# A change to a kernel

A Trainium2 kernel in raw Bass. Each change is traced through the code before it is run; then its result is given, and at the end why.

## The inputs

From the reference program:

~~~python
kernel_name = 'mk_conv_preact_d2_conv_nchw64_07db83'
~~~

The reference program's inputs, by name, type and shape:

~~~text
x: float32 [4, 64, 256, 256]
L0_conv_w_in: float32 [510, 64]
L0_conv_w_dw: float32 [170, 1, 3, 3]
L0_conv_fft_weight: float32 [170, 1, 1, 8, 5]
L0_conv_w_out: float32 [64, 170]
L1_conv_ln1_g: float32 [2, 64]
L1_conv_ln1_b: float32 [2, 64]
L1_conv_lam_re: float32 [2, 64]
L1_conv_lam_im: float32 [2, 64]
L1_conv_B_re: float32 [2, 64, 64]
L1_conv_B_im: float32 [2, 64, 64]
L1_conv_C_re: float32 [2, 64, 128]
L1_conv_C_im: float32 [2, 64, 128]
L1_conv_D: float32 [2, 64]
L1_conv_log_step: float32 [2, 64]
L1_conv_ln2_g: float32 [2, 64]
L1_conv_ln2_b: float32 [2, 64]
L1_conv_ff_enc: float32 [2, 64, 64]
L1_conv_ff_dec: float32 [2, 64, 64]
L1_conv_fusion_w: float32 [64, 128]
L1_conv_fusion_b: float32 [64]
~~~

## The kernel

This version passes the check below. Parts that the changes do not touch are left out, as marked.

~~~python
import concourse.bass as bass
from concourse import mybir
import numpy as np
F32 = mybir.dt.float32
F32R = mybir.dt.float32r
I32 = mybir.dt.int32
ALU = mybir.AluOpType
ACT = mybir.ActivationFunctionType
C, H, W, HID = 64, 256, 256, 170
PX = H * W
NS = 64
T = 8
NG = 16
HL = HID - 128
EPS = 1e-5
NT = 64
# ... lines 17 to 19 left out
NW = 8
W_CONV, W_U, W_G42, W_GATE, W_FR, NWP = 0, 640, 746, 852, 980, 1150
SEMAPHORES = (
# ... lines 23 to 30 stand in the diff
    "kD", "kC", "kTo", "fi_in0", "fi_in1", "fl_in0", "fl_in1", "fq0", "yd", "y", "gl", "x2", "cc", "sr", "w", "tw", "va", "se", "tb",
    "rsb", "bd", "n2", "scanb", "tnb", "tq", "tx", "X1", "X", "av0", "av1", "avs0", "avs1", "ah0", "ah1", "ost", "finv", "finh", "il",
)
class Chain:
    def __init__(self, e, sem):
        self.e, self.sem, self.n = e, sem, 0
# ... lines 37 to 40 left out
def constants():
    k = {}
    basis, sel = [], []
    y, x = np.meshgrid(np.arange(8), np.arange(8), indexing="ij")
    seen = set()
    for kx in range(5):
        for ky in range(8):
            if kx in (0, 4):
# ... lines 49 to 52 left out
                row = np.zeros(40)
# ... lines 54 to 56 left out
            else:
                row = np.zeros(40)
                row[ky * 5 + kx] = 1.0
                alone = False
            ph = 2 * np.pi * (ky * y + kx * x) / 8
            for f in (np.cos,) if alone else (np.cos, np.sin):
                v = f(ph).reshape(64)
                basis.append(v / np.linalg.norm(v))
                sel.append(row)
    R = np.array(basis)
# ... lines 67 to 73 stand in the diff
    k["k_ctr"] = (p[:, None] // 64 == p[None, :] // 64) * ((p[:, None] == p[None, :]) - 1.0 / 64)
    e = np.zeros((128, 4, 32))
    b = np.zeros((4, 32, 4, 4, 128))
    mask = np.zeros((4, 32, 1))
# ... lines 78 to 85 left out
    k["k_E"] = np.concatenate([e.reshape(128, 128), mask.reshape(128, 1), np.kron(np.eye(4), np.ones((32, 1)))], 1)
    k["k_Bc"] = np.concatenate([b.sum(3).reshape(128, 512), np.roll(b.sum(3), 64, 3).reshape(128, 512)], 1)
    k["k_id"] = 1.0 * (p[:, None] % 64 == np.arange(64)[None, :])
    return {n: np.ascontiguousarray(v, dtype=np.float32) for n, v in k.items()}
def build(nc, a, NB):
    offset = [(nc.sbuf_base + 31) // 32 * 32]
    def at(name, shape, dt=F32):
        n = int(np.prod(shape[1:])) * 4
        t = nc.alloc_sbuf_tensor_at(name, shape, dt, offset=offset[0])
        offset[0] += (n + 31) // 32 * 32
        assert offset[0] <= nc.sbuf_usable_end, (name, offset[0])
        return t
# ... lines 98 to 102 left out
    x1h_d = dram("x1h_d", [NB, 2, C, H, 128])
    x1v_d = dram("x1v_d", [NB, 16, 2, C, 2, 128, 8])
    fx_d = dram("fx_d", [NB, 2, NG, 128, 2048])
    fl_d = dram("fl_d", [NB, 2, NG, 128, 2048])
    acc_d = dram("acc_d", [NB, 16, 2, C, 2, 128, 8])
# ... lines 108 to 117 left out
    bias = at("bias", [128, 1])
    g1 = at("g1", [128, 2])
    gn, ga = at("gn", [128, 12]), at("ga", [128, 12])
    pm1 = at("pm1", [128, 128])
    vb, nm = gn[:, 2:3], ga[:, 3:4]
    base = offset[0]
    LW = at("LW", [128, 1819])
    base0 = offset[0]
    cv128 = LW[:, W_CONV:W_U].rearrange("p (a b) -> p a b", a=5)
    Wt, woA, wo42 = LW[:, NWP:1490], LW[:, 1490:1554], LW[0:106, 1554:1682]
    ctr, wd = LW[:, 1682:1810], LW[:, 1810:1819]
    CC = at("CC", [128, 2, 4224])
    off_p = offset[0]
# ... lines 131 to 152 left out
    wdw = at("wdw", [128, 9, HID])
    winT = at("winT", [128, 3 * HID])
    fwT = at("fwT", [40, HID])
    woT = at("woT", [HL, 64])
    sel = at("sel", [40, 128])
# ... lines 158 to 170 left out
    off_s = offset[0]
    offset[0] = off_p
    gin = [[at(f"gin{i}", [128, 2048]) for i in range(2)]]
# ... lines 174 to 190 stand in the diff
    F128 = [at(f"F128{i}", [128, 2, 512]) for i in range(2)]
    F42 = [at(f"F42{i}", [106, 512]) for i in range(2)]
    FP42 = [[at(f"FQ{i}{p}", [106, 512], F32R) for p in range(2)] for i in range(2)]
    WO = [at(f"WO{i}", [106, 128], F32R) for i in range(2)]
    xo = [at(f"xo{i}", [128, 2048]) for i in range(2)]
    x1h = [t[0:64, :].rearrange("c (p r w) -> c p r w", p=2, r=8) for t in xo]
    x1v = [t[64:128, :].rearrange("c (k p v h w) -> c k p v h w", k=16, p=2, v=2, h=4) for t in xo]
# ... lines 198 to 200 left out
    offset[0] = base
    S = [at(f"S{i}", [128, 8194]) for i in range(2)]
# ... lines 203 to 207 left out
    base1 = offset[0]
# ... lines 209 to 213 left out
    offset[0] += 2048
    off_f = offset[0]
    fx = [at(f"fx{i}", [128, 4, 512]) for i in range(2)]
    fp = [[at(f"fp{i}{p}", [128, 4, 512], F32R) for p in range(2)] for i in range(2)]
    off_t = offset[0]
    tt = at("tt", [128, 4, 512])
    Y = [at(f"Y{i}", [128, 2, 512]) for i in range(2)]
    off_e = offset[0]
    offset[0] = base1
# ... lines 223 to 229 left out
    fi, fq = fx[::-1], fp[::-1]
    assert offset[0] <= off_f
    assert offset[0] <= off_t
    offset[0] = off_t
    NW = 8
    tW = at("tW", [128, NW, 512])
    assert offset[0] >= off_e
    off_v = offset[0]
    av = [at(f"av{i}", [128, 2, 128, 8]) for i in range(2)]
# ... lines 239 to 245 stand in the diff
    def meeting(e, k, working=True):
        if working:
# ... lines 248 to 251 left out
    def setup_sp(e):
        for dst, src in [
                (sel[:], a["k_sel"]), (pm1[:], a["k_pm1"]), (C2[:], a["C2"]),
                (ctr, a["k_ctr"]), (En[:], a["k_E"]), (Bc0[:], a["k_Bc"]), (idn[:], a["k_id"]),
                (par[:], a["par"]), (Bt[:], a["Bt"]), (BB[:], a["BB"]), (Ct[:], a["Ct"]), (Dv[:], a["Dv"]),
                (wdw[:], a["wdw"]), (wd, a["wd42"]), (winT[:], a["winT"]), (fwT[:], a["fwT"]), (woT[:], a["woT"][128:HID, :]),
                (woT0[:], a["woT"][0:128, :]), (enc[:], a["enc"]), (decT[:], a["decT"]), (wfT[:], a["wfT"]),
                (fb[:], a["fb"]), (g2[:], a["g2"]), (b2[:], a["b2"]), (g1[:], a["g1"]), (b1[:], a["b1"])]:
            e.dma_start(dst, src).then_inc(sem["ld"], 16)
# ... lines 261 to 265 left out
        for i, c in enumerate((slice(0, 2048), slice(2048, 4096))):
# ... lines 267 to 272 left out
        e.wait_ge(sem["LW"], 1)
        e.wait_ge(sem["LWp"], 1)
        e.dma_start(lw_d, LW[:]).then_inc(sem["kst"], 16)
        e.wait_ge(sem["kst"], 16 * STORES)
    def setup_dve(e, own):
# ... lines 278 to 347 left out
        P = [(pw[:, i, 0, :], pw[:, i, 1, :]) for i in range(9)]
# ... lines 349 to 398 left out
        while m < 512:
            A, B = [tm[:, j, :].rearrange("p (d m) -> p d m", d=2)[:, :, 0:m] for j in range(2)]
# ... lines 401 to 487 left out
        told(e.tensor_copy(Wt[:, HID:2 * HID], ps[5][:, 0:HID]), "LW", 1)
    def setup_pool(e, own):
        def copy(o, v):
            own(e.tensor_scalar(o, v, 1.0, None, ALU.mult))
        e.wait_ge(sem["ld"], 16 * LOADS)
        e.memset(LW[:, 0:1682], 0.0).then_inc(sem["LW0"], 1)
# ... lines 494 to 497 left out
        for j, hf, tap in taps:
            own(e.tensor_tensor(cv128[hf, j, :], winT[hf, HID:HID + 128], wdw[hf, tap, 0:128], ALU.mult))
        for hf, c in ((lo, W_U), (hi, W_U + 64)):
            copy(LW[hf, c:c + HL], winT[hf, HID + 128:2 * HID])
        for hf, c in ((lo, W_G42), (hi, W_G42 + 64)):
# ... lines 503 to 518 left out
    def setup_pe(e):
        e.wait_ge(sem["ld"], 16 * LOADS)
        e.matmul(ps[5][:, 0:HID], sel[:], fwT[:], start=True, stop=True).then_inc(sem["wt"], 1)
        for dr in range(2):
# ... lines 523 to 525 left out
            for lag in range(-7, 8):
                bank, col = divmod((lag + 7) * 64, 512)
# ... lines 528 to 560 left out
    def gn1_sp(e, b, k):
        if k >= 2:
            e.wait_ge(sem["gn1b"], 16 * b + k - 1)
        for h in range(2):
            src = a["x"][b, :, 128 * h + 8 * k:128 * h + 8 * k + 8, :].rearrange("c h w -> c (h w)")
            e.dma_start(gin[b > 0][k % 2][64 * h:64 * h + 64, :], src).then_inc(sem[f"gin{k % 2}"], 16)
    def gn1_dve(e, b, t):
        k, j = divmod(t, 4)
        if j == 0:
            e.wait_ge(sem[f"gin{k % 2}"], 32 * (8 * b + k // 2 + 1))
        ins = e.bn_stats(st1[b > 0][:, t, :], gin[b > 0][k % 2][:, 512 * j:512 * j + 512])
# ... lines 572 to 596 left out
        e.wait_ge(sem["gnx"], n + 1)
    def gn_act(e, n, g):
# ... lines 599 to 604 stand in the diff
        e.wait_ge(sem[f"sth{st % 2}"], 32 * (16 * b + st // 2 + 1))
    def stv_there(e, b, st):
# ... lines 607 to 609 left out
    def load_h_rows(e, b, t):
        if t >= NT:
            return
        e.wait_ge(sem["p2"], NT * b + t + 1)
        if t >= 2:
            e.wait_ge(sem["gate42"], NT * b + t - 1)
        for p in range(2):
            e.dma_start(HH[t % 2][64 * p:64 * p + 64, :, :].bitcast(F32),
                        PP[t % 2][0:64, :, 130 * p:130 * p + 1170].bitcast(F32)).then_inc(sem[f"h{t % 2}"], 16)
    def load_raw(e, b, st):
        lo, hi = (1 if st == 0 else 0), (9 if st == 31 else 10)
# ... lines 621 to 644 stand in the diff
            gn1_sp(e, b + 1, 0)
        load_h_rows(e, b, 3)
        for st in range(32):
            if b and st == 1:
                store_rows(e, b - 1, NG - 1)
            if b + 1 < NB and st % 2 == 0 and st < 30:
# ... lines 651 to 656 stand in the diff
                load_raw(e, b, st + 3)
            for p in range(2):
                e.dma_start(x1h_d[b, p, :, 8 * st:8 * st + 8, :], x1h[st % 2][:, p, :, :]).then_inc(sem[f"sth{st % 2}"], 16)
            if st == 31:
                e.wait_ge(sem["x1va"], b + 1)
                e.wait_ge(sem["x1vp"], b + 1)
            else:
                e.wait_ge(sem["x1v"], 31 * b + st + 1)
            for p in range(2):
                for v in range(2):
                    e.dma_start(x1v_d[b, :, p, :, v, 4 * st:4 * st + 4, :].rearrange("k c h w -> c k h w"),
                                x1v[st % 2][:, :, p, v, :, :]).then_inc(sem[f"stv{st % 2}"], 16)
            load_h_rows(e, b, 2 * st + 5)
        for st in (30, 31):
            sth_there(e, b, st)
# ... lines 672 to 700 stand in the diff
            m = xr[t % 2][:, :, 64 * i:64 * i + 64]
            for p in range(2):
                ins = e.matmul(ps[i][:], w(p, W_GATE, 128), m, start=(p == 0), stop=(p == 1))
            ins.then_inc(sem["gate"], 1)
        def conv(t, i, blocks):
            if t >= NT:
                return
            if blocks[0] == 0:
                if i == 0:
                    e.wait_ge(sem["p2"], NT * b + t + 1)
                if t:
                    e.wait_ge(sem["fu"], 2 * (NT * b + t - 1) + i + 1)
            col = 64 * i
            if blocks[0] == 2 or i and blocks[0] == 0:
                h_there(e, b, t)
            for j in blocks:
                if j == 4:
                    if i == 0:
                        e.wait_ge(sem["xr"], NT * b + t + 1)
                    m = xr[t % 2][:, :, 64 * i:64 * i + 64]
                    for p in range(2):
                        e.matmul(ps[2 + i][:], w(p, W_CONV + 512, 128), m, start=False, stop=False)
                    continue
                for pw_, px in PARTS:
                    u, v = P[t % 2][px], Hh[t % 2][px]
                    m = (u[:, 0:8, col:col + 64], u[:, 2:10, col + 1:col + 65], v[:, 0:8, col + 2:col + 66],
                         v[:, 1:9, col:col + 64])[j]
                    e.matmul(ps[2 + i][:], w(pw_, W_CONV + 128 * j, 128), m,
                             start=(j == 0 and pw_ == 0 and px == 0), stop=False)
        def pointwise(t, k):
# ... lines 731 to 734 left out
            if t:
                if k < 2:
                    e.wait_ge(sem["ge"], 2 * (NT * b + t - 1) + k + 1)
                else:
                    e.wait_ge(sem["ge42"], NT * b + t)
# ... lines 740 to 742 left out
            ins.then_inc(sem["um"], 1)
        def gate42(t):
            e.wait_ge(sem["uc"], 3 * (NT * b + t) + 3)
            for pw_, px in PARTS:
                ins = e.matmul(ps[5][0:106, :], w(pw_, W_G42, 106), Hh[t % 2][px][:, 1:8:2, 1:129],
                               start=(pw_ == 0 and px == 0), stop=(pw_ == 1))
# ... lines 749 to 772 stand in the diff
            if t < 0:
                return
# ... lines 775 to 851 stand in the diff
                e.wait_ge(sem["fu"], 2 * (NT * b + t - 2) + i + 1)
            e.activation(G[t % 2][:, i, :], ps[i][:], ACT.Gelu).then_inc(sem["ge"], 1)
        def ge42(t):
            e.wait_ge(sem["gate42"], NT * b + t + 1)
            if t >= 2:
                e.wait_ge(sem["fu42"], NT * b + t - 1)
            e.activation(G42[t % 2][:], ps[5][0:106, :], ACT.Gelu).then_inc(sem["ge42"], 1)
        def fh42(t):
            if t < 0:
                return
            e.wait_ge(sem["fu42"], NT * b + t + 1)
            if t >= 2:
                e.wait_ge(sem["wout"], NT * b + t - 1)
            e.activation(FP42[t % 2][0][:], F42[t % 2][:], ACT.Copy).then_inc(sem["fh42"], 1)
        def uc(t, k):
            if t >= NT:
                return
            e.wait_ge(sem["um"], 3 * (NT * b + t) + k + 1)
            if t >= 2 and k == 0:
                e.wait_ge(sem["tap"], 9 * (NT * b + t - 1))
            e.activation(U[t % 2][:, 3 * k:3 * k + 3, :].rearrange("c r w -> c (r w)"), ps[(0, 1, 5)[k]][0:106, 0:390],
                         ACT.Copy).then_inc(sem["uc"], 1)
        def columns(st):
            e.wait_ge(sem["x1"], NT * b + 2 * st + 2)
            if st >= 2:
                stv_there(e, b, st - 2)
            for ph in range(2):
                for pw_ in range(2):
# ... lines 880 to 903 stand in the diff
                ins = e.activation(xr[t % 2][hf], src, ACT.Copy)
            ins.then_inc(sem["xr"], 1)
        if not b:
            wp1(e, b)
# ... lines 908 to 942 stand in the diff
        stv_there(e, b, 29)
        for ph, pw_ in ((0, 0), (0, 1), (1, 0)):
            dst, src = to_columns(31, ph, pw_)
            ins = e.activation(dst, src, ACT.Copy)
        ins.then_inc(sem["x1va"], 1)
    def to_columns(st, ph, pw_):
        return (x1v[st % 2][:, :, ph, pw_, :, :].rearrange("c k h w -> c h k w"),
                x1h[st % 2][:, pw_, :, :].rearrange("c (h p) (k w) -> c p h k w", p=2, w=8)[:, ph])
    def l0_pool(e, own, b):
        if not b:
            pads(e, own, b)
        e.wait_ge(sem["x1"], NT * (b + 1))
        stv_there(e, b, 29)
        dst, src = to_columns(31, 1, 1)
        e.tensor_scalar(dst, src, 1.0, None, ALU.mult).then_inc(sem["x1vp"], 1)
    def pads(e, own, b):
        mean = ga[:, 8:9]
# ... lines 960 to 963 left out
        for i in range(3):
            for hf, c in ((slice(0, 64), 0), (slice(0, 64), 257), (slice(64, 128), 256), (slice(64, 128), 257)):
                own(e.tensor_scalar(raw[i][hf, :, c], mean[hf].to_broadcast([64, 10]), 1.0, None, ALU.mult))
            if i == 0:
                e.tensor_scalar(raw[0][:, 0, :], mean.to_broadcast([128, 258]), 1.0, None, ALU.mult).then_inc(sem["pad"], 1)
        e.drain().then_inc(sem["pad"], 1)
    def wp1(e, b):
        if b:
            e.wait_ge(sem["lw"], 16 * b)
# ... lines 973 to 983 stand in the diff
            return
        st, dt = divmod(t, 2)
        if dt == 0:
            raw_here(e, b, st)
        if t in (0, 2):
            e.wait_ge(sem["pad"], 2 * b + 1 + t // 2)
        if t == 62:
            e.wait_ge(sem["pad31"], b + 1)
        if t >= 2:
            e.wait_ge(sem["gate42"], NT * b + t - 1)
            h_there(e, b, t - 2)
        e.activation(P[t % 2][0][:], raw[st % 3][:, :, 128 * dt:128 * dt + 130], ACT.Identity, bias=nm).then_inc(sem["p1"], 1)
    def l0_dve(e, own, b):
        def p2(t):
            if t >= NT:
                return
            st, dt = divmod(t, 2)
# ... lines 1001 to 1015 stand in the diff
            if t >= 2 and i == 0:
                e.wait_ge(sem["wout"], NT * b + t - 1)
            e.tensor_tensor(F128[t % 2][:, i, :], ps[2 + i][:], G[t % 2][:, i, :], ALU.mult).then_inc(sem["fu"], 1)
        def depthwise(t, taps):
            if t >= NT:
                return
            o = F42[t % 2][:].rearrange("c (a w) -> c a w", a=4)
            for i in taps:
                y, x = divmod(i, 3)
                u = U[t % 2][:, y:y + 7:2, x:x + 128]
                if i == 0:
                    e.wait_ge(sem["uc"], 3 * (NT * b + t) + 3)
                    ins = e.tensor_scalar(o, u, wd[0:106, 0:1], None, ALU.mult)
                else:
                    e.wait_ge(sem["tap"], 9 * (NT * b + t) + i)
                    ins = e.scalar_tensor_tensor(o, u, wd[0:106, i:i + 1], o, ALU.mult, ALU.add)
                ins.then_inc(sem["tap"], 1)
# ... lines 1033 to 1039 stand in the diff
        def fl42(t):
            if t < 0:
                return
            e.wait_ge(sem["fh42"], NT * b + t + 1)
            if t >= 2:
                e.wait_ge(sem["wout"], NT * b + t - 1)
            e.tensor_tensor(FP42[t % 2][1][:], F42[t % 2][:], FP42[t % 2][0][:].bitcast(F32),
                            ALU.subtract).then_inc(sem["fl42"], 1)
        def x1(t):
            if t < 0:
                return
            st, dt = divmod(t, 2)
            e.wait_ge(sem["wout"], NT * b + t + 1)
            if b and t == 0:
                e.wait_ge(sem["finh"], M * b)
            if st >= 2 and dt == 0:
                sth_there(e, b, st - 2)
# ... lines 1057 to 1063 stand in the diff
        def bn(t):
            st, dt = divmod(t, 2)
            if not dt:
# ... lines 1067 to 1069 left out
            e.wait_ge(sem["x1"], NT * b + 2 * st + 2)
            v = x1h[st % 2][:].rearrange("c p r w -> c (p r w)")
            for j in (0, 1) if dt else (2, 3):
                ins = e.bn_stats(st2[:, 4 * st + j, :], v[:, 512 * j:512 * j + 512])
            if t == NT:
                ins.then_inc(sem["bn2"], 1)
# ... lines 1076 to 1093 stand in the diff
            if t == 60:
# ... lines 1095 to 1101 stand in the diff
                fl42(t)
            if b + 1 < NB and t >= 2:
# ... lines 1104 to 1107 left out
        x1(NT - 1)
# ... lines 1109 to 1118 left out
        if b + 1 < NB:
            gn_aggr(e, 2 * b + 2, 128, st1[1], ga, 16 * (b + 2))
# ... lines 1121 to 1123 left out
    def load_x(e, b, d, g):
# ... lines 1125 to 1127 left out
        for p in range(2):
            for odd in range(2):
                src = (x1v_d[b, g, p ^ odd].rearrange("c v (o h) w -> c v o (h w)", o=2) if d else
                       x1h_d[b, p ^ odd, :, 16 * g:16 * g + 16, :].rearrange("c (v o h) w -> c v o (h w)", v=2, o=2))
                dst = xin[g % 2][64 * p:64 * p + 64, :].rearrange("c (v o k) -> c v o k", v=2, o=2)
                e.dma_start(dst[:, :, odd], src[:, :, odd]).then_inc(sem[f"xin{g % 2}"], 16)
# ... lines 1134 to 1184 left out
    def deviations_b(e, own, f, n, done, value, out):
# ... lines 1186 to 1191 left out
        e.tensor_tensor(RD[:].rearrange("k (q c) -> k q c", q=4), rs[:].unsqueeze(1).to_broadcast([128, 4, 128]),
                        own_q.unsqueeze(2).to_broadcast([128, 4, 128]), ALU.mult).then_inc(sem[out], 1)
# ... lines 1194 to 1284 left out
    def pa_act(e, b, d):
        f = phase(b, d)
        def xcsq(g, i):
# ... lines 1288 to 1297 left out
            e.activation(u, x, ACT.Square, bias=vb).then_inc(sem["sq0"], 1)
            if g >= 2:
                e.wait_ge(sem["nn"], M * f + n - 7)
            e.activation(v, x, ACT.Identity, bias=vb).then_inc(sem["sq"], 1)
        def round_(g, i):
# ... lines 1303 to 1308 left out
            e.activation(piece(fp[g % 2][0], i, d), piece(fx[g % 2], i, d), ACT.Copy).then_inc(sem["f1"], 1)
        def blocks(g):
            if g < 0:
                return
            e.wait_ge(sem["rs"], NG * f + g + 1)
            if g:
                e.wait_ge(sem["bc"], M * f + 4 * g)
            for q in range(4):
                ins = e.activation(RD[:, 128 * q:128 * q + 128], rs[:], ACT.Identity, scale=own_q[:, q:q + 1])
            ins.then_inc(sem["rd"], 1)
        e.wait_ge(sem["vb"], b + 1)
        for g in range(NG + 1):
# ... lines 1321 to 1327 left out
            if g < NG:
# ... lines 1329 to 1331 left out
                e.activation(rs[:], ps[2][:, 0:128], ACT.Sqrt, bias=eps[:]).then_inc(sem["sd"], 1)
# ... lines 1333 to 1415 left out
    def pa_pool(e, b, d):
        f = phase(b, d)
        for g in range(NG):
            if g:
                turn_pool(e, f, g - 1, slice(0, 64), 512 * g + 1, d)
# ... lines 1421 to 1448 left out
    def pb_sp(e, b, d):
        f = phase(b, d)
        def load(n):
# ... lines 1452 to 1455 left out
            e.dma_start(fi[n % 2][:].rearrange("p a b -> p (a b)"), fx_d[b, d, order[n]]).then_inc(sem[f"fi_in{n % 2}"], 16)
        def load_v(n):
            if n >= 2:
                e.wait_ge(sem[f"avs{n % 2}"], 16 * (8 * b + (n - 2) // 2 + 1))
            for p, hf in ((0, slice(64, 128)), (1, slice(0, 64))):
                e.dma_start(av[n % 2][hf].rearrange("c v h w -> c (v h w)"),
                            x1v_d[b, order[n], p].rearrange("c v h w -> c (v h w)")).then_inc(sem[f"av{n % 2}"], 16)
        def load_h(n):
            g = order[n]
            for p in range(2):
                if n >= 2:
                    e.wait_ge(sem["il"], M * b + 4 * (n - 2) + 2 * p + 2)
                for v, hf in ((0, slice(64, 128)), (1, slice(0, 64))):
# ... lines 1469 to 1484 left out
        for n in range(NG + 1 if d else NG + 2):
            if 2 <= n + 2 < NG:
                load(n + 2)
            if n == NG - 1:
                if d:
                    ahead_a(e, b, 0)
                elif b + 1 < NB:
                    ahead_0(e, b + 1)
# ... lines 1493 to 1498 left out
                    load_v(n + 1)
            if not d and n >= 2:
# ... lines 1501 to 1507 stand in the diff
                elif n == NG:
                    for t in range(3):
                        load_h_rows(e, b + 1, t)
# ... lines 1511 to 1532 left out
    def fin_v(e, b, m):
        n, s = divmod(m, 4)
# ... lines 1535 to 1540 left out
    def fin_h(e, b, m):
        n, s = divmod(m, 4)
# ... lines 1543 to 1550 left out
    def interleave(e, b, n, i):
        p, v = divmod(i, 2)
# ... lines 1553 to 1556 left out
        hf = slice(64, 128) if v == 0 else slice(0, 64)
        x = ah[n % 2][hf, p, :].rearrange("c (k h w) -> c h k w", k=16, h=8)
        y = oh[64 * p:64 * p + 64].rearrange("c h (k w v) -> c v h k w", k=16, v=2)[:, v]
        e.activation(y, x, ACT.Identity, bias=bias[hf]).then_inc(sem["il"], 1)
    def pb_pe(e, b, d):
# ... lines 1562 to 1564 left out
        def first(m):
            n, s = divmod(m, 4)
# ... lines 1567 to 1582 left out
        def second(m):
            n, s = divmod(m, 4)
# ... lines 1585 to 1635 left out
    def pb_act(e, b, d):
        f = phase(b, d)
        def part(n, s):
# ... lines 1639 to 1642 left out
            e.activation(fq[n % 2][0][:, s, :], fi[n % 2][:, s, :], ACT.Copy).then_inc(sem["fq0"], 1)
        for m in range(M + 2 if d else M + 9):
            n, s = divmod(m, 4)
            if s == 1 and 1 <= n <= NG:
# ... lines 1647 to 1649 left out
                e.activation(rs[:], ps[4][:, 0:128], ACT.Sqrt, bias=eps[:]).then_inc(sem["se"], 1)
# ... lines 1651 to 1662 left out
            if 1 <= m <= M:
# ... lines 1664 to 1666 left out
                e.activation(sr[:, (m - 1) % 4, :], ps[2][:], ACT.Square, bias=cC[:, d:d + 1]).then_inc(sem["sr"], 1)
# ... lines 1668 to 1756 left out
    def vector(e):
# ... lines 1758 to 1761 left out
        gn_dve(e, own, 0, 128, ga, ps[0], ps[1])
# ... lines 1763 to 1768 left out
    def scalar(e):
# ... lines 1770 to 1772 left out
        gn_act(e, 0, ga)
# ... lines 1774 to 1780 left out
    def tensor(e):
# ... lines 1782 to 1784 left out
        gn_pe(e, 0, 128, ga, ps[0], ps[1])
# ... lines 1786 to 1820 left out
def layout(x, L0_conv_w_in, L0_conv_w_dw, L0_conv_fft_weight, L0_conv_w_out, L1_conv_ln1_g, L1_conv_ln1_b,
# ... lines 1822 to 1824 left out
    cat, A = np.concatenate, np.asarray
    def lanes(v):
        return cat([A(v).T, A(v).T], 0)
    def both(v):
        v = A(v)
        return cat([np.tile(v.reshape(1, 128), (128, 1)), lanes(v)], 1)
# ... lines 1831 to 1836 stand in the diff
    bb = pair(L1_conv_B_re, L1_conv_B_im, (1, 0, 2))
    m["BB"] = cat([bb, bb], 0)
    ct = pair(L1_conv_C_re, L1_conv_C_im, (2, 0, 1))
    m["Ct"] = ct
    m["C2"] = cat([np.stack([ct[0:64, :, j], ct[64:128, :, j]], 2) for j in range(2)], 0)
    m["Dv"], m["g1"], m["b1"] = lanes(L1_conv_D), lanes(L1_conv_ln1_g), lanes(L1_conv_ln1_b)
    m["g2"], m["b2"] = lanes(L1_conv_ln2_g), lanes(L1_conv_ln2_b)
    m["wdw"] = np.tile(A(L0_conv_w_dw).reshape(HID, 9).T[None], (128, 1, 1))
    wd = A(L0_conv_w_dw).reshape(HID, 9)[128:HID]
    gap = np.zeros((64 - HL, 9), wd.dtype)
    m["wd42"] = cat([wd, gap, wd, gap], 0)
    m["winT"] = cat([A(L0_conv_w_in).T] * 2, 0)
    m["fwT"] = A(L0_conv_fft_weight).reshape(HID, 40).T
    m["woT"] = A(L0_conv_w_out).T
    m["enc"] = A(L1_conv_ff_enc).transpose(1, 0, 2)
    m["decT"] = A(L1_conv_ff_dec).transpose(2, 0, 1)
    m["wfT"] = A(L1_conv_fusion_w).reshape(64, 2, 64).transpose(2, 1, 0)
    m["fb"] = np.tile(A(L1_conv_fusion_b).reshape(64, 1), (2, 1))
    m.update(constants())
    return {n: np.ascontiguousarray(v) for n, v in m.items()}
def kernel(**inputs):
# ... lines 1858 to 1863 left out
    a["out"] = nc.dram_tensor("out", [NB, C, H, W], F32, kind="ExternalOutput").ap()
    build(nc, a, NB)
    return run_bass_kernel_spmd(nc, [arrays], core_ids=[0]).results[0]["out"]
~~~

## The check

Each version is built for the chip and then run in the instruction-level simulator with its race detector on. The run must end, and the outputs must be finite and agree with the reference within bounds. A version can fail by a data race, a semaphore race, a deadlock, NaN or inf, wrong values, a read of memory that it has not written, or a refusal by the build. The simulator fills memory that was never written with NaN and refuses most reads of bytes that still belong to an earlier tile.

## Change 1, to the kernel above

~~~diff
--- before.py
+++ after.py
@@ -23,8 +23,8 @@
     "ld", "chain_dve", "chain_pool", "eps", "angle", "sine", "BP", "tab", "TB", "parts", "wt", "lags", "gall", "e1", "E1",
     "wu", "Wbd", "wwc", "biasp", "cB", "cBp", "cD", "cDp", "LW0", "LWp", "LW", "kst", "met",
     "gin0", "gin1", "gn1b", "gnm", "gnM", "gnv", "gnV", "gne", "gnS", "gnx",
-    "lw", "rt", "raw0", "raw1", "raw2", "sth0", "sth1", "stv0", "stv1", "pad", "pad31", "wp0", "wp", "p1", "p2", "h0", "h1", "um", "uc", "tap", "ad", "xb",
-    "xr", "xs", "xf", "fs", "z", "gate", "ge", "gate42", "ge42", "fi", "fi42", "fu", "fu42", "fh42", "fl42", "wout", "x1", "x1v", "x1va", "x1vp",
+    "lw", "rt", "raw0", "raw1", "raw2", "sth0", "sth1", "stv0", "stv1", "pad", "pad31", "wp0", "wp", "p1", "p2", "h0", "h1", "um", "uc", "tap", "ad", "xt0", "xt1", "xt2",
+    "xr", "fa", "xh", "xs", "z", "gate", "ge", "gate42", "ge42", "fi", "fi42", "fu", "fu42", "fh42", "fl42", "wout", "x1", "x1v", "x1va", "x1vp",
     "bn2", "Mb", "vbp", "vb",
     "xin0", "xin1", "kB", "kTi", "ctr", "sq0", "sq", "var", "sd", "rs", "rd", "bc", "nn", "f1", "f2", "bm", "t", "badd", "baddd",
     "scan", "tn", "fxs0", "fxs1", "fls0", "fls1", "yl0", "yl1",
@@ -67,7 +67,10 @@
     Rb = np.kron(np.eye(2), R)
     k["k_R42"] = Rb.reshape(128, 2, 4, 2, 8).transpose(0, 3, 2, 1, 4).reshape(128, 128)
     k["k_Rblk"] = np.concatenate([R, R], 0)
-    k["k_Rfwd"] = Rb.T
+    Rt = np.concatenate([R, R], 0).reshape(2, 64, 64).transpose(0, 2, 1).reshape(128, 64).copy()
+    Rt[:, 0] = 1.0 / 64
+    k["k_Rfwd"] = Rt
+    sel[0] = 8.0 * sel[0]
     k["k_sel"] = np.concatenate([np.array(sel), np.array(sel)], 0).T
     p = np.arange(128)
     k["k_pm1"] = 0.25 * ((p[:, None] % 64) // 2 == (p[None, :] % 64) // 2)
@@ -174,17 +177,23 @@
     st1 = [at("st1", [128, 64, 6])]
     assert offset[0] <= off_p + 2 * 4224 * 8
     offset[0] = base0
-    Rblk, R42, Rfwd = at("Rblk", [128, 64]), at("R42", [128, 128]), at("Rfwd", [128, 128])
-    WP = [at(f"WP{i}", [128, NWP], F32R) for i in range(2)]
+    off_r = base0 + 10496
+    Rblk, R42, Rfwd = at("Rblk", [128, 64]), at("R42", [128, 128]), at("Rfwd", [128, 64])
+    WP = [at(f"WP{i}", [128, W_FR], F32R) for i in range(2)]
+    FR = at("FR", [128, HID])
+    assert offset[0] <= off_r
+    offset[0] = off_r
     raw = [at(f"raw{i}", [128, 10, 258]) for i in range(3)]
     PP = [at(f"P{i}", [128, 2, 1300], F32R) for i in range(2)]
     HH = [at(f"H{i}", [128, 2, 1170], F32R) for i in range(2)]
     P = [[t[:, p, :].rearrange("c (r w) -> c r w", w=130) for p in range(2)] for t in PP]
     Hh = [[t[:, p, :].rearrange("c (r w) -> c r w", w=130) for p in range(2)] for t in HH]
     U = [at(f"U{i}", [106, 9, 130]) for i in range(2)]
-    xb = [at(f"xb{i}", [128, 1024], F32R) for i in range(2)]
+    off_x = offset[0]
+    xh = [at(f"xh{i}", [128, 4, 2, 64]) for i in range(2)]
+    offset[0] = off_x + 8192
     xr = [at(f"xr{i}", [128, 8, 128], F32R) for i in range(2)]
-    XF = [at(f"XF{i}", [128, 2 * HID]) for i in range(2)]
+    offset[0] += 2752
     Z = [at(f"Z{i}", [128, 8, HID]) for i in range(2)]
     G = [at(f"G{i}", [128, 2, 512]) for i in range(2)]
     G42 = [at(f"G42{i}", [106, 512]) for i in range(2)]
@@ -239,7 +248,10 @@
     offset[0] = off_v
     ah = [at(f"ah{i}", [128, 2, 1024]) for i in range(2)]
     oh = at("oh", [128, 8, 256])
-    ps = [nc.alloc_psum_tensor(f"ps{i}", [128, 512], F32) for i in range(8)]
+    XT = [at(f"XT{i}", [128, 512]) for i in range(3)]
+    ps = [nc.alloc_psum_tensor(f"ps{i}", [128, 512], F32) for i in range(6)]
+    ps67 = nc.alloc_psum_tensor("ps6", [128, 2, 512], F32)
+    ps += [ps67[:, i, :] for i in range(2)]
     sem = {n: nc.alloc_semaphore(f"s_{n}") for n in SEMAPHORES}
     def phase(b, d):
         return 2 * b + 1 - d
@@ -599,6 +611,7 @@
         e.wait_ge(sem["gne"], n + 1)
         e.activation(g[:, 10:11], g[:, 9:10], ACT.Sqrt).then_inc(sem["gnS"], 1)
     RAWS = (11, 11, 10)
+    XTS = (22, 21, 21)
     def raw_here(e, b, st):
         e.wait_ge(sem[f"raw{st % 3}"], 32 * (RAWS[st % 3] * b + st // 3 + 1))
     def sth_there(e, b, st):
@@ -621,24 +634,39 @@
         for h in range(2):
             e.dma_start(raw[st % 3][64 * h:64 * h + 64, lo:hi, 1 - h:257 - h],
                         a["x"][b, :, 8 * st - 1 + lo:8 * st - 1 + hi, :]).then_inc(sem[f"raw{st % 3}"], 16)
+    def load_xt(e, b, t):
+        if t >= NT:
+            return
+        if t >= 3:
+            e.wait_ge(sem["fa"], NT * b + t - 2)
+        elif b:
+            e.wait_ge(sem["fa"], NT * b)
+        e.dma_start(XT[t % 3][:], a["xT"][b, t]).then_inc(sem[f"xt{t % 3}"], 16)
+    def xt_there(e, b, t):
+        e.wait_ge(sem[f"xt{t % 3}"], 16 * (XTS[t % 3] * b + t // 3 + 1))
     def ahead_0(e, b):
         if b:
             e.wait_ge(sem["X"], 16 * phase(b - 1, 0) + NG)
             e.dma_start(LW[:], lw_d).then_inc(sem["lw"], 16)
         load_raw(e, b, 0)
+        load_xt(e, b, 0)
         e.dma_start(Rfwd[:], a["k_Rfwd"]).then_inc(sem["rt"], 16)
         e.dma_start(Rblk[:], a["k_Rblk"]).then_inc(sem["rt"], 16)
         e.dma_start(R42[:], a["k_R42"]).then_inc(sem["rt"], 16)
     def l0_sp(e, b):
+        if not b:
+            ahead_0(e, b)
+            load_h_rows(e, b, 0)
+            load_xt(e, b, 1)
+            load_raw(e, b, 1)
+            load_h_rows(e, b, 1)
+            load_xt(e, b, 2)
+            load_raw(e, b, 2)
+            load_h_rows(e, b, 2)
+        for t in (3, 4, 5):
+            load_xt(e, b, t)
         if b:
             store_rows(e, b - 1, NG - 2)
-        else:
-            ahead_0(e, b)
-            load_h_rows(e, b, 0)
-            load_raw(e, b, 1)
-            load_h_rows(e, b, 1)
-            load_raw(e, b, 2)
-            load_h_rows(e, b, 2)
         if b + 1 < NB:
             if b:
                 e.wait_ge(sem["finh"], M * b)
@@ -651,6 +679,8 @@
                 gn1_sp(e, b + 1, st // 2 + 1)
             e.wait_ge(sem["x1"], NT * b + 2 * st + 2)
             load_h_rows(e, b, 2 * st + 4)
+            load_xt(e, b, 2 * st + 6)
+            load_xt(e, b, 2 * st + 7)
             if st + 3 < 32:
                 e.wait_ge(sem["p2"], NT * b + 2 * st + 2)
                 e.wait_ge(sem["p1"], NT * b + 2 * st + 2)
@@ -672,29 +702,42 @@
             stv_there(e, b, st)
         e.wait_ge(sem["fi42"], NT * (b + 1))
         ahead_a(e, b, 1)
+    def slot(k):
+        p, j = divmod(k, 2)
+        return 4 * (p // 2) + 2 * j + p % 2
     def l0_pe(e, b):
         def w(part, c, n):
             return WP[part][:, c:c + n]
-        def xs(t, c):
+        def forward(t):
             if t >= NT:
                 return
-            n = 4 * t + c
-            if c == 0:
-                e.wait_ge(sem["xb"], NT * b + t + 1)
-            if n:
-                e.wait_ge(sem["z"], 4 * NT * b + n)
-            for j in range(2):
-                k = 128 * (2 * c + j)
-                for p in range(2):
-                    ins = e.matmul(ps[6][:, HID * j:HID * j + HID], xb[t % 2][:, k:k + 128], w(p, W_FR, HID),
-                                   start=(p == 0), stop=(p == 1))
+            xt_there(e, b, t)
+            if t:
+                e.wait_ge(sem["z"], 2 * (NT * b + t) - (2 if t > 1 else 0))
+            if t == 2:
+                e.wait_ge(sem["xh"], NT * b + 2)
+            for k in range(8):
+                p, j = divmod(k, 2)
+                for i in range(2):
+                    hf = slice(64 * i, 64 * i + 64)
+                    ins = e.matmul(ps[6 + i][64 * j:64 * j + 64, 64 * p:64 * p + 64], XT[t % 3][hf, 64 * k:64 * k + 64],
+                                   Rfwd[hf, :], start=True, stop=True, skip_group_check=True)
+            ins.then_inc(sem["fa"], 1)
+        def point(t, h):
+            if t >= NT:
+                return
+            if h:
+                e.wait_ge(sem["z"], 2 * (NT * b + t) + 1)
+            else:
+                e.wait_ge(sem["xh"], NT * b + min(t + 2, NT) if t else NT * b + 1)
+            for p in range(2):
+                for j in range(2):
+                    hf = slice(64 * j, 64 * j + 64)
+                    for i in range(2):
+                        ins = e.matmul(ps[6 + j][64 * i:64 * i + 64, HID * p:HID * p + HID],
+                                       xh[t % 2][hf, 2 * h + p, i, :], FR[hf, :], start=True, stop=True,
+                                       skip_group_check=True)
             ins.then_inc(sem["xs"], 1)
-        def fs(t, c):
-            if t >= NT:
-                return
-            n = 4 * t + c
-            e.wait_ge(sem["xf"], 4 * NT * b + n + 1)
-            e.matmul(ps[6][:, 0:2 * HID], Rfwd[:], XF[n % 2][:], start=True, stop=True).then_inc(sem["fs"], 1)
         def gate(t, i):
             e.wait_ge(sem["uc"], 3 * (NT * b + t) + i + 1)
             e.wait_ge(sem["xr"], NT * b + t + 1)
@@ -749,24 +792,27 @@
             ins.then_inc(sem["gate42"], 1)
         def finv(t):
             for k in range(8):
-                if k % 2 == 0:
-                    e.wait_ge(sem["z"], 4 * (NT * b + t) + k // 2 + 1)
+                if k % 4 == 0:
+                    e.wait_ge(sem["z"], 2 * (NT * b + t) + k // 4 + 1)
                 for i in range(2):
                     hf = slice(64 * i, 64 * i + 64)
                     o = ps[2 + i][:].rearrange("p (r k c) -> p r k c", r=8, k=8)[:, :, k, :]
                     for q in (slice(0, 64), slice(64, 128)):
-                        ins = e.matmul(o[q], Z[t % 2][hf, k, q], Rblk[hf, :], start=False, stop=(k == 7))
+                        ins = e.matmul(o[q], Z[t % 2][hf, slot(k), q], Rblk[hf, :], start=False, stop=(k == 7))
                     if k == 7:
                         ins.then_inc(sem["fi"], 1)
         def finv42(t):
-            e.wait_ge(sem["z"], 4 * (NT * b + t) + 4)
-            if t:
-                e.wait_ge(sem["ad"], NT * b + t)
+            o42 = ps[4 if t < NT - 1 else 5]
+            e.wait_ge(sem["z"], 2 * (NT * b + t) + 2)
+            if t == NT - 1:
+                e.wait_ge(sem["ge42"], NT * (b + 1))
+            elif t:
+                e.wait_ge(sem["x1"], NT * b + t)
             R = R42[:].rearrange("k (p a i w) -> k p a i w", p=2, a=4, i=2)
             for k in range(8):
                 for p in range(2):
-                    o = ps[4][64 * p:64 * p + HL, :].rearrange("p (a i k w) -> p k a i w", a=4, i=2, k=8)
-                    ins = e.matmul(o[:, k], Z[t % 2][:, k, 128:HID], R[:, p], start=True,
+                    o = o42[64 * p:64 * p + HL, :].rearrange("p (a i k w) -> p k a i w", a=4, i=2, k=8)
+                    ins = e.matmul(o[:, k], Z[t % 2][:, slot(k), 128:HID], R[:, p], start=True,
                                    stop=True, skip_group_check=True)
             ins.then_inc(sem["fi42"], 1)
         def wout(t):
@@ -775,77 +821,70 @@
             e.wait_ge(sem["fu"], 2 * (NT * b + t) + 2)
             if t:
                 e.wait_ge(sem["x1"], NT * b + t)
+            if t < NT - 1:
+                e.wait_ge(sem["ad"], NT * b + t + 1)
             s = t % 2
             m = F128[s][:].rearrange("c i (a q w) -> c q a i w", q=2, w=64)
             for p in range(2):
-                e.matmul(ps[7][64 * p:64 * p + 64, :], woA, m[:, p], start=True, stop=False, skip_group_check=True)
+                e.matmul(ps[4][64 * p:64 * p + 64, :], woA, m[:, p], start=True, stop=False, skip_group_check=True)
             e.wait_ge(sem["fl42"], NT * b + t + 1)
             for w, x in PARTS:
-                ins = e.matmul(ps[7][:], WO[w][:], FP42[s][x][:], start=False, stop=(w == 1), skip_group_check=True)
+                ins = e.matmul(ps[4][:], WO[w][:], FP42[s][x][:], start=False, stop=(w == 1), skip_group_check=True)
             ins.then_inc(sem["wout"], 1)
         e.wait_ge(sem["wp"], b + 1)
         e.wait_ge(sem["rt"], 48 * (b + 1))
         if b:
             e.wait_ge(sem["n2"], M * (phase(b - 1, 0) + 1))
-        xs(0, 0)
+        forward(0)
         conv(0, 0, range(2))
         conv(0, 1, range(2))
         for k in range(3):
             pointwise(0, k)
         e.matmul(ps[4][0:106, :], w(0, W_U, 106), HH[0][:, 0, 0:512], start=True, stop=True)
-        fs(0, 0)
+        point(0, 0)
         conv(0, 0, range(2, 5))
-        xs(0, 1)
         conv(0, 1, range(2, 3))
-        fs(0, 1)
+        point(0, 1)
         conv(0, 1, range(3, 5))
-        xs(0, 2)
         gate(0, 0)
         gate(0, 1)
-        fs(0, 2)
+        forward(1)
         gate42(0)
-        xs(0, 3)
-        fs(0, 3)
         for t in range(NT):
             if t:
                 gate(t, 0)
                 gate(t, 1)
                 conv(t, 0, range(2, 5))
-            xs(t + 1, 0)
+            forward(t + 2)
             if t:
-                conv(t, 1, range(3))
-            fs(t + 1, 0)
-            if t:
-                conv(t, 1, range(3, 5))
+                conv(t, 1, range(5))
             finv(t)
-            xs(t + 1, 1)
+            point(t + 1, 0)
             if t:
                 gate42(t)
-            fs(t + 1, 1)
             pointwise(t + 1, 0)
             pointwise(t + 1, 1)
-            xs(t + 1, 2)
             if t == NT - 1:
                 finv42(t)
             wout(t - 1)
-            fs(t + 1, 2)
             pointwise(t + 1, 2)
             conv(t + 1, 0, range(1))
-            xs(t + 1, 3)
+            point(t + 1, 1)
             if t < NT - 1:
                 finv42(t)
             conv(t + 1, 0, range(1, 2))
-            fs(t + 1, 3)
         wout(NT - 1)
     def l0_act(e, b):
-        def xf(t, c):
+        def coefficients(t):
             if t >= NT:
                 return
-            n = 4 * t + c
-            e.wait_ge(sem["xs"], 4 * NT * b + n + 1)
-            if n >= 2:
-                e.wait_ge(sem["fs"], 4 * NT * b + n - 1)
-            e.activation(XF[n % 2][:], ps[6][:, 0:2 * HID], ACT.Copy).then_inc(sem["xf"], 1)
+            e.wait_ge(sem["fa"], NT * b + t + 1)
+            if t >= 2:
+                e.wait_ge(sem["xs"], 2 * (NT * b + t - 1))
+            v = xh[t % 2][:].rearrange("c p i k -> c i p k")
+            u = ps67[:, :, 0:256].rearrange("c i (p k) -> c i p k", p=4)
+            e.activation(v[:, :, :, 1:64], u[:, :, :, 1:64], ACT.Copy)
+            e.activation(v[:, :, :, 0:1], u[:, :, :, 0:1], ACT.Identity, bias=nm).then_inc(sem["xh"], 1)
         def ge(t, i):
             e.wait_ge(sem["gate"], 2 * (NT * b + t) + i + 1)
             if t >= 2:
@@ -880,24 +919,13 @@
                     dst, src = to_columns(st, ph, pw_)
                     ins = e.activation(dst, src, ACT.Copy)
             ins.then_inc(sem["x1v"], 1)
-        def blocks(t):
+        def rows(t):
             if t >= NT:
                 return
             e.wait_ge(sem["p1"], NT * b + t + 1)
             e.wait_ge(sem["p2"], NT * b + t + 1)
             if t >= 2:
                 e.wait_ge(sem["fi"], 2 * (NT * b + t - 2) + 2)
-            for p in range(2):
-                hf = slice(64 * p, 64 * p + 64)
-                for i in range(2):
-                    c = 64 * i + 1 - p
-                    dst = xb[t % 2][hf, :].rearrange("c (k i r w) -> c i r k w", k=8, i=2, r=8)[:, i]
-                    src = P[t % 2][p][hf, 1:9, c:c + 64].rearrange("c r (k w) -> c r k w", w=8).bitcast(F32)
-                    ins = e.activation(dst, src, ACT.Copy)
-            ins.then_inc(sem["xb"], 1)
-        def rows(t):
-            if t >= NT:
-                return
             for p in range(2):
                 hf = slice(64 * p, 64 * p + 64)
                 src = P[t % 2][p][hf, 1:9, 1 - p:129 - p].bitcast(F32)
@@ -908,35 +936,28 @@
             p1(e, b, 0)
         else:
             e.wait_ge(sem["n2"], M * (phase(b - 1, 0) + 1))
-        blocks(0)
+        coefficients(0)
         rows(0)
         p1(e, b, 1)
-        xf(0, 0)
         for k in range(3):
             uc(0, k)
-        blocks(1)
         rows(1)
-        for c in range(1, 4):
-            xf(0, c)
+        coefficients(1)
         for t in range(NT):
             ge(t, 0)
             ge(t, 1)
-            xf(t + 1, 0)
             fh42(t - 1)
+            coefficients(t + 2)
             if b and t in (0, 1, 2, 4):
                 for i in (0, 1) if t in (0, 2) else (2, 3):
                     interleave(e, b - 1, NG - 2 + (t >= 2), i)
             if t >= 3 and t % 2:
                 columns((t - 3) // 2)
-            xf(t + 1, 1)
             ge42(t)
             uc(t + 1, 0)
             uc(t + 1, 1)
-            xf(t + 1, 2)
             p1(e, b, t + 2)
             uc(t + 1, 2)
-            xf(t + 1, 3)
-            blocks(t + 2)
             rows(t + 2)
         fh42(NT - 1)
         e.wait_ge(sem["x1"], NT * (b + 1))
@@ -973,11 +994,12 @@
         else:
             e.wait_ge(sem["gnx"], 1)
         e.activation(WO[0][:], wo42, ACT.Copy)
-        e.activation(WP[0][:], LW[:, 0:NWP], ACT.Identity, scale=ga[:, 0:1]).then_inc(sem["wp0"], 1)
+        e.activation(FR[:], LW[:, W_FR:NWP], ACT.Identity, scale=ga[:, 0:1])
+        e.activation(WP[0][:], LW[:, 0:W_FR], ACT.Identity, scale=ga[:, 0:1]).then_inc(sem["wp0"], 1)
     def wp2(e, b):
         e.wait_ge(sem["wp0"], b + 1)
         e.tensor_tensor(WO[1][:], wo42, WO[0][:].bitcast(F32), ALU.subtract)
-        e.scalar_tensor_tensor(WP[1][:], LW[:, 0:NWP], ga[:, 0:1], WP[0][:].bitcast(F32), ALU.mult,
+        e.scalar_tensor_tensor(WP[1][:], LW[:, 0:W_FR], ga[:, 0:1], WP[0][:].bitcast(F32), ALU.mult,
                                ALU.subtract).then_inc(sem["wp"], 1)
     def p1(e, b, t):
         if t >= NT:
@@ -1001,15 +1023,14 @@
             e.wait_ge(sem["p1"], NT * b + t + 1)
             e.scalar_tensor_tensor(P[t % 2][1][:], raw[st % 3][:, :, 128 * dt:128 * dt + 130], nm,
                                    P[t % 2][0][:].bitcast(F32), ALU.add, ALU.subtract).then_inc(sem["p2"], 1)
-        def z(t, c):
+        def z(t, h):
             if t >= NT:
                 return
-            n = 4 * t + c
-            e.wait_ge(sem["fs"], 4 * NT * b + n + 1)
-            if t >= 2 and c == 0:
+            e.wait_ge(sem["xs"], 2 * (NT * b + t) + h + 1)
+            if t >= 2 and h == 0:
                 e.wait_ge(sem["fi42"], NT * b + t - 1)
-            e.tensor_tensor(Z[t % 2][:, 2 * c:2 * c + 2, :].rearrange("p a b -> p (a b)"),
-                            ps[6][:, 0:2 * HID], Wt, ALU.mult).then_inc(sem["z"], 1)
+            e.tensor_tensor(Z[t % 2][:, 4 * h:4 * h + 4, :].rearrange("q (j p) h -> q j (p h)", j=2), ps67[:, :, 0:2 * HID],
+                            Wt.unsqueeze(1).to_broadcast([128, 2, 2 * HID]), ALU.mult).then_inc(sem["z"], 1)
         def fu(t, i):
             e.wait_ge(sem["fi"], 2 * (NT * b + t) + i + 1)
             e.wait_ge(sem["ge"], 2 * (NT * b + t) + i + 1)
@@ -1033,7 +1054,7 @@
         def fu42(t):
             e.wait_ge(sem["fi42"], NT * b + t + 1)
             e.wait_ge(sem["tap"], 9 * (NT * b + t + 1))
-            e.tensor_tensor(F42[t % 2][:], ps[4][0:106, :], F42[t % 2][:], ALU.add).then_inc(sem["ad"], 1)
+            e.tensor_tensor(F42[t % 2][:], ps[4 if t < NT - 1 else 5][0:106, :], F42[t % 2][:], ALU.add).then_inc(sem["ad"], 1)
             e.wait_ge(sem["ad"], NT * b + t + 1)
             e.wait_ge(sem["ge42"], NT * b + t + 1)
             e.tensor_tensor(F42[t % 2][:], F42[t % 2][:], G42[t % 2][:], ALU.mult).then_inc(sem["fu42"], 1)
@@ -1057,7 +1078,7 @@
                 e.wait_ge(sem["x1v"], 31 * b + st - 1)
             for p in range(2):
                 o = x1h[st % 2].rearrange("c p (a q) w -> c q p a w", q=2)[:, p, :, :, 64 * dt:64 * dt + 64]
-                u = ps[7][64 * p:64 * p + 64, :].rearrange("c (a w p) -> c p a w", a=4, p=2)
+                u = ps[4][64 * p:64 * p + 64, :].rearrange("c (a w p) -> c p a w", a=4, p=2)
                 r = raw[st % 3][0:64, 1 + p:8 + p:2, 128 * dt + 1:128 * dt + 129].rearrange("c r (w p) -> c p r w", p=2)
                 ins = e.tensor_tensor(o, u, r, ALU.add)
             ins.then_inc(sem["x1"], 1)
@@ -1076,18 +1097,16 @@
         wp2(e, b)
         for t in range(2):
             p2(t)
-        for c in range(4):
-            z(0, c)
+        for h in range(2):
+            z(0, h)
         depthwise(0, range(4))
         for t in range(NT):
-            z(t + 1, 0)
             depthwise(t, range(4, 7))
             fu(t, 0)
             fu(t, 1)
-            z(t + 1, 1)
+            z(t + 1, 0)
             fl42(t - 1)
             depthwise(t, range(7, 9))
-            z(t + 1, 2)
             if t == NT - 1:
                 fu42(t)
             x1(t - 1)
@@ -1095,7 +1114,7 @@
                 e.tensor_copy(raw[1][:, 9, :], ga[:, 8:9].to_broadcast([128, 258])).then_inc(sem["pad31"], 1)
                 e.wait_ge(sem["pad31"], b + 1)
             p2(t + 2)
-            z(t + 1, 3)
+            z(t + 1, 1)
             if t < NT - 1:
                 fu42(t)
             else:
@@ -1501,7 +1520,9 @@
                 if n < NG:
                     load_h(n)
                 if n == NG - 1 and b + 1 < NB:
+                    load_xt(e, b + 1, 1)
                     load_raw(e, b + 1, 1)
+                    load_xt(e, b + 1, 2)
                     load_raw(e, b + 1, 2)
                 if n < NG or b + 1 == NB:
                     store_rows(e, b, n - 2)
@@ -1831,6 +1852,7 @@
     def pair(re, im, perm):
         return np.stack([A(re).transpose(perm), A(im).transpose(perm)], 2)
     m = {"x": A(x)}
+    m["xT"] = A(x).reshape(-1, C, 32, 8, 2, 2, 8, 8).transpose(0, 2, 4, 5, 3, 7, 6, 1).reshape(-1, NT, 128, 512)
     m["par"] = np.stack([both(L1_conv_lam_re), both(L1_conv_lam_im), both(L1_conv_log_step)], 1)
     bt = pair(L1_conv_B_re, L1_conv_B_im, (2, 0, 1))
     m["Bt"] = cat([bt, bt], 0)
~~~

### Trace

1. Hunks, in order.
 - Semaphores: xb, xf and fs go; xt0..2, fa and xh arrive.
 - Constants: `k_Rfwd` becomes [128,64] with column 0 = 1/64, and `sel[0]` is scaled by 8.
 - SBUF: Rfwd, WP and FR packed below `off_r`; xh replaces xb, XF becomes a gap, XT[3] follows oh.
 - PSUM: banks 6 and 7 become ps67.
 - SP: load_xt, new prologue and loop loads; XTS and xt_there serve PE's forward.
 - PE: slot, forward, point; finv, finv42 and wout change, wout moving to ps[4].
 - ACT: coefficients and rows; wp1 writes FR.
 - DVE: z in two halves, fu42 and x1 on new banks.
 - pb_sp loads XT 1 and 2; layout adds xT.

2. Do the indices agree? xT's transpose gives partition 64i+8r+w and column 64k+c. forward contracts one half i, so with k=2p+j it writes channel 64j+c, column 64p+q of bank 6+i. xh is [channel, p, i, q], and `v`/`u` match as [128,2,4,63] and [128,2,4,1]. point writes partition 64i+q, columns 170p.., in bank 6+j. z stores that at index 4h+2j+p. For k=5, slot gives p=2, j=1: 4+2+0=6, and z has h=1, j=1, p=0: 4+2+0=6. Agrees.

3. Is the scale right? The DC row was 1/8 per pixel. Now it is 1/64, a mean, so adding `nm` removes the group mean exactly, and the factor 8 in `sel[0]` restores the product. The other basis rows sum to zero, so the raw mean vanishes there. `sel[0] = 8.0 * sel[0]` makes a new array and touches no shared row. FR needs the weights in both partition halves; the old stacked high/low contraction of xb already required that.

4. Space in bytes for the head. Before: 256+512+512+2*4608=10496. Now: 256+512+256+2*3936+704=9600, below `off_r`. Does anything after it move? xh takes 4096 of a reserved 8192, and the XF gap is 2*1376=2752. Later l0 buffers stay put, and FR lies inside the span WP used to cover. XT adds 6144 bytes after oh. The total cannot be formed from the printed lines.

5. Can XT alias a live buffer? ah and oh are live in l0 during `interleave` beside xo, so they sit clear of the main l0 buffers, and XT lies beyond both. av ends 16384 bytes after off_v, while XT starts 24576 after it. The second gin set is left out. Two gin tiles and st1 placed after xo would take 17920 bytes, less than the 24576 before XT.

6. XT counts: t%3=0 has 22 loads, the others 21, matching XTS. Load 3 waits fa>=1, and load 6 waits fa>=4, which is forward(3), the slot's previous reader. With b=1, loads 0 to 2 wait fa>=64. The last loop gives t=68,69, which return. Are all t issued? 0 in ahead_0, 1 and 2 in the prologue or pb_sp, 3 to 5 at the l0 start, then 2st+6 and 2st+7. Complete.

7. ps67, first trips. forward(0); coefficients(0) waits fa>=1; point(0,0) waits xh>=1; z(0,0) waits xs>=1; point(0,1) waits z>=1; forward(1) waits z>=2. forward(2) waits z>=2 and xh>=2, and point(1,0) waits xh>=3, so forward(2)'s coefficients have been read. forward(3) waits z>=4, which is z(1,1). Middle: forward(32) waits z>=62, z(30,1). point(31,0) waits xh>=33.

8. Last trip: forward(64) returns without its wait, so can point(63,0) overwrite point(62,1) before z(62,1) reads it? In iteration 62 finv(62) precedes it and waits z>=126 at k=4. That is z(62,1), so the suspicion closes.

9. xh reuse: coefficients(t) waits xs>=2(t-1), so point(t-2,1) is complete. Z reuse: z(t,0) waits fi42>=t-1, and finv42(t-2) follows finv(t-2) on PE; the Trainium skill states that matmuls complete in program order.

10. Bank 4 is shared. finv42(t) waits x1>=t, so x1(t-1) has left it. wout(t) waits ad>=t+1, so fu42(t)'s read is over. At t=63 finv42 runs before wout(62), hence ps[5]; it waits ge42>=64, which ends the read of gate42(63). wout(62) waits ad>=63. wout(63) waits x1>=63. The fl42 wait puts fu42(63) before later PE work.

11. The gap rows 42..63 of ps[4] now hold old wout sums. Do they reach the output? They enter F42, which is multiplied by G42. W_G42's gap columns come from the zero memset, so Gelu gives 0, and wo42's gap rows are zero as well. They are finite times zero.

12. PE tile rule: the Trainium skill's PSUM page says writes from different row tiles into one bank collide. forward uses row half i only in bank 6+i, and point uses row half j only in bank 6+j. Column halves may differ. Nothing accumulates there, so each start=True clearing bits is harmless. A read spanning two banks is allowed by the skill's advanced details.

13. Deadlock trace. ACT's coefficients(1) waits fa>=2; PE reaches forward(1) after gate(0,1), needing uc, xr and z>=2, all available, and SP has issued XT1 after h row 0. ACT coefficients(2) needs forward(2), before PE's wait for xh>=3. DVE z(1,0) follows fu(0,1), which finv(0) releases. point(1,1) needs z>=3, then z(1,1), finv42(0), fu42(0). SP's load 5 waits fa>=3, which is forward(2) and needs no XT load later than XT2. In iteration 63, DVE's fu42(63) needs finv42(63), which needs ge42(63); ACT's columns(30) before it needs x1>=62, already done. No cycle.

14. FR and the first xh copy carry no increment, but later ACT instructions do, and the queue is strict FIFO. ga is rewritten after x1(63), behind all nm reads. conv(t,1,range(5)) still calls h_there, and xr was waited for with i=0.

15. Left open: for b>=1, forward(0) now writes ps[7] right after the n2 wait, earlier than wout(0) did. The pb lines that last use bank 7 are left out. pa's first write to ps[4] after x1(63) is also unprinted.

16. Forecast: no printed access is left unordered. The riskiest new one is point(63,0) over bank 6 and 7 data, closed by finv(62)'s z>=126. A pass is expected, with residual risk in XT's unseen space total and the hidden bank 7 reader.

Verdict before the run: it passes the check (chance of passing: 80 in 100).

### Result

The version passed the check. It also gave the right result on a Trainium2 chip.

## Why change 1 passed

A near version failed with a data race:

~~~text
PsumBankConflict: PSUM bank conflict (core 0): Activation READ(ps6) and the earlier PE WRITE(ps6) both use PSUM bank 6, partitions 0-31, and nothing orders them: the earlier instruction is PE instruction #225 and engine Activation is only synchronized with PE instructions through #217.
Prior Instruction I-53154 :  PE Matmult out=[dt.float32@ps6_set+64:[[1024, 64], [1, 64]]] in=[dt.float32@Rfwd_110_set:[[64, 64], [1, 64]], dt.float32@XT2_188_set+128:[[512, 64], [1, 64]]] start_tensor_calc=True stop_tensor_calc=True tile_size=(64, 64) tile_position=(0, 0) 
[cut]
~~~

From that version to this one:

~~~diff
--- before.py
+++ after.py
@@ -655,7 +655,5 @@
         e.dma_start(R42[:], a["k_R42"]).then_inc(sem["rt"], 16)
     def l0_sp(e, b):
-        if b:
-            store_rows(e, b - 1, NG - 2)
-        else:
+        if not b:
             ahead_0(e, b)
             load_h_rows(e, b, 0)
@@ -666,4 +664,8 @@
             load_raw(e, b, 2)
             load_h_rows(e, b, 2)
+        for t in (3, 4, 5):
+            load_xt(e, b, t)
+        if b:
+            store_rows(e, b - 1, NG - 2)
         if b + 1 < NB:
             if b:
@@ -671,6 +673,4 @@
             gn1_sp(e, b + 1, 0)
         load_h_rows(e, b, 3)
-        for t in (3, 4, 5):
-            load_xt(e, b, t)
         for st in range(32):
             if b and st == 1:
@@ -715,4 +715,6 @@
             if t:
                 e.wait_ge(sem["z"], 2 * (NT * b + t) - (2 if t > 1 else 0))
+            if t == 2:
+                e.wait_ge(sem["xh"], NT * b + 2)
             for k in range(8):
                 p, j = divmod(k, 2)
@@ -801,7 +803,9 @@
                         ins.then_inc(sem["fi"], 1)
         def finv42(t):
-            o42 = ps[4 if t < NT - 1 else 6]
+            o42 = ps[4 if t < NT - 1 else 5]
             e.wait_ge(sem["z"], 2 * (NT * b + t) + 2)
-            if t and t < NT - 1:
+            if t == NT - 1:
+                e.wait_ge(sem["ge42"], NT * (b + 1))
+            elif t:
                 e.wait_ge(sem["x1"], NT * b + t)
             R = R42[:].rearrange("k (p a i w) -> k p a i w", p=2, a=4, i=2)
@@ -1051,5 +1055,5 @@
             e.wait_ge(sem["fi42"], NT * b + t + 1)
             e.wait_ge(sem["tap"], 9 * (NT * b + t + 1))
-            e.tensor_tensor(F42[t % 2][:], ps[4 if t < NT - 1 else 6][0:106, :], F42[t % 2][:], ALU.add).then_inc(sem["ad"], 1)
+            e.tensor_tensor(F42[t % 2][:], ps[4 if t < NT - 1 else 5][0:106, :], F42[t % 2][:], ALU.add).then_inc(sem["ad"], 1)
             e.wait_ge(sem["ad"], NT * b + t + 1)
             e.wait_ge(sem["ge42"], NT * b + t + 1)
~~~

The tightest place is the start of the bank 6 and 7 rotation. `forward(1)` fills both banks and `coefficients(1)` reads them on ACT. PE reaches `forward(2)` in loop trip 0.

Its z wait is 2*2-2 = 2, the count `forward(1)` already met, so it says nothing of `coefficients(1)`. The preceding `point(0, 0)` waited only for xh>=1. The added `if t == 2:` wait for `NT * b + 2` supplies the missing edge. From `forward(3)` on, `point(t-2, 0)` has already waited xh>=t: `point(1, 0)` waits xh>=3.

The near version lacks that wait. Its message names an Activation read of ps6 and an earlier PE write reading `XT2` at +128 into ps6 at +64. That is k=2, p=1, i=0 of a `forward` with t%3=2. ACT is ordered only through PE #217, the write is #225. The message does not give t, but of the calls with t%3=2 only t=2 lacks the cover of `point(t-2, 0)`. The rule, that two engines on one bank and quadrant must be ordered, comes from the message and the skill's PSUM page.

The moved loads close a second trap. With `load_xt` 3 to 5 after `load_h_rows(b, 3)`, SP waits gate42>=2 while PE waits for XT 3 in `forward(3)`, ahead of `gate42(1)`: a cycle. The near version has this order too, but its message reports only the bank conflict, so no printed run shows the deadlock.

The trace in hindsight. The forecast was right. Step 7 decided it: it lists "forward(2) waits z>=2 and xh>=2", though it never says that the xh part is what holds back the overwrite of `forward(1)`'s data before `coefficients(1)` reads it. Step 16 names `point(63,0)` as the riskiest access instead. Step 13 tests load 5 but not its place before `load_h_rows(b, 3)`. Step 15 rested on left-out lines, and step 5 in part on the unprinted second gin set. The pass settles XT's space. The doubts about bank 7 and ps[4] gave no fault in the runs made.

To carry over. When a PSUM bank pair is rotated between PE writers and two reading engines, check the first trips separately: a wait that protects the steady state may come from an earlier call that does not yet exist in trip 0. When loads move in a DMA queue, check which waits stand ahead of them.
